# A change to a kernel

A Trainium2 kernel in raw Bass. Each change is traced through the code before it is run; then its result is given, and at the end why.

## The inputs

The reference program's inputs, by name, type and shape:

~~~text
x: float32 [8192, 128]
adj: float32 [8192, 8192]
L0_gnn_gcn_w: float32 [128, 128]
L0_gnn_gcn_b: float32 [128]
L0_gnn_ln_g: float32 [128]
L0_gnn_ln_b: float32 [128]
L0_gnn_w_in: float32 [128, 512]
L0_gnn_conv_w: float32 [256, 4]
L0_gnn_conv_b: float32 [256]
L0_gnn_w_xp: float32 [256, 40]
L0_gnn_w_dt: float32 [8, 256]
L0_gnn_b_dt: float32 [256]
L0_gnn_A_log: float32 [256, 16]
L0_gnn_D_skip: float32 [256]
L0_gnn_w_out: float32 [256, 128]
L0_ffn_W_ih: float32 [512, 128]
L0_ffn_W_hh: float32 [512, 128]
L0_ffn_b_ih: float32 [512]
L0_ffn_b_hh: float32 [512]
L0_ffn_W_lin: float32 [2, 128]
L0_ffn_b_lin: float32 [2]
L0_ffn_fw_att: float32 [1, 128]
L0_ffn_bw_att: float32 [1, 128]
~~~

## The kernel

This version passes the check below. Parts that the changes do not touch are left out, as marked.

~~~python
from contextlib import ExitStack
import numpy as np
import concourse.bass as bass
from concourse import mybir
N = 8192
D = 128
P = 128
CH = 512
NC = N // CH
BLK = N // P
PB = 4
PIECES = BLK // PB
# ... lines 13 to 15 left out
DIRECT = NC - 3
DI = 256
HV = DI // P
DS = 16
TAPS = 4
HALO = TAPS - 1
# ... lines 22 to 24 left out
SEG = 32
WARM = 32
NSEG = N // SEG
SPC = CH // SEG
HS = NSEG // 2
BG = 2
# ... lines 31 to 40 left out
VSIZE = dict(gcn_b=1, ln_g=1, ln_b=1, conv_b=HV, conv_w=HV * TAPS, b_dt=HV, d_skip=HV, fw=1, bw=1,
             a_log=HV * DS, w_lin=2, b_lin=2)
VOFF, _o = {}, 0
for _n, _s in VSIZE.items():
    VOFF[_n] = _o
    _o += _s
VTOT = _o
# ... lines 48 to 53 stand in the diff
POST_STEPS = sum(s[2] == "post" for s in SHARED)
def shared_index(step, k, pre, post):
    if isinstance(k, int):
        before = PRE_STEPS * (min(k, NC + 1) - 1) + POST_STEPS * max(0, k - 3)
    else:
        before = (PRE_STEPS + POST_STEPS) * k - (PRE_STEPS + 3 * POST_STEPS)
    names = [s[0] for s in SHARED if (pre and s[2] == "pre") or (post and s[2] == "post")]
    return before + names.index(step)
# ... lines 62 to 70 left out
def wait(eng, sem, value):
    if not (isinstance(value, int) and value <= 0):
        eng.wait_ge(sem, value)
# ... lines 74 to 83 left out
def build(nc, adj_t, x_rows, x_t, weights, vectors, lstm_bias, out_t):
# ... lines 85 to 88 left out
    xl_dram = nc.dram_tensor("xl_scratch", (NC, P, CH), F32, kind="Internal").ap()
    ctx = ExitStack()
    with ctx:
        def sb(name, shape, dt=F32):
            return ctx.enter_context(nc.sbuf_tensor(name, shape, dt))
        def sem(name):
            return ctx.enter_context(nc.semaphore(name))
        xh = sb("xh", [P, (SEG + 1) * NSEG])
        xn = xh[:, 0:N].rearrange("p (b d) -> p b d", d=D)
        hs = xh[:, :].rearrange("p (t s) -> p t s", s=NSEG)
        ring = sb("ring", [P, RING * PB * CH])
        xls = ring[:, :].rearrange("p (c t) -> p c t", c=NC)
# ... lines 101 to 105 left out
        ones_w = sb("ones_w", [P, P])
# ... lines 107 to 112 left out
        c_two = sb("c_two", [P, CH])
# ... lines 114 to 116 left out
        flag = sb("flag", [1, 1], I32)
        WORK = 29 * 1024 + 128
        work = sb("work", [P, WORK])
        at = [0]
        def carve(n):
            a = at[0]
            at[0] += n
            assert at[0] <= WORK, at[0]
            return work[:, a:a + n]
        def halves(ap):
            return ap.rearrange("p (h t) -> p h t", h=HV)
        W2 = HV * CH
# ... lines 129 to 151 stand in the diff
            return ap.rearrange("p h (t s) -> p h s t", s=SPC)
        sq_rows = work[:, 0:GB * D].rearrange("p (b d) -> p b d", d=D)
        stat = work[:, 4096:4096 + 4 * BLK].rearrange("p (k b) -> p k b", k=4)
# ... lines 155 to 162 stand in the diff
        c_st = tg_c[:, NSEG:2 * NSEG]
# ... lines 164 to 170 stand in the diff
        passes = carve(1)
        wlin = carve(P)
        tie = carve(1)
# ... lines 174 to 184 stand in the diff
            o = WOFF[name]
            return w_sb[:, o + lo:o + (WSIZE[name] if hi is None else hi)]
        def V(name, i=0):
            return v_sb[:, VOFF[name] + i:VOFF[name] + i + 1]
        bank = [ctx.enter_context(nc.psum_tensor(f"bank{i}", [P, CH], F32)) for i in range(8)]
        mixed, shared = bank[0], bank[2]
        da = [bank[1][:, :], bank[7][:, :]]
        y_bank = [bank[0], bank[6]]
        ident = xh[:, CH:CH + P]
        c_sb = [xh[:, (2 + i) * CH:(3 + i) * CH] for i in range(2)]
        b_bank = [bank[3], bank[4]]
# ... lines 196 to 208 stand in the diff
        c_row_in = [sem(f"c_row_in{i}") for i in range(2)]
        c_stored = sem("c_stored")
        row_sum, row_mean, row_centred, row_sq = sems("row_sum row_mean row_centred row_sq")
        row_var, row_ln, row_rstd, xn_ready = sems("row_var row_ln row_rstd xn_ready")
        adj_used, mixed_copied = sems("adj_used mixed_copied")
        shared_written, shared_read = sems("shared_written shared_read")
        squared, ln_ready, rstd_ready, h_ready = sems("squared ln_ready rstd_ready h_ready")
        cen_ready, pool_hc_done = sems("cen_ready pool_hc_done")
        halo_ready, tap_ready, tap_done, u_ready, sz_ready = sems("halo_ready tap_ready tap_done u_ready sz_ready")
        high_ready, r1_ready, mid_rounded, mid_ready, low_ready = sems("high_ready r1_ready mid_rounded mid_ready low_ready")
        pos_dt, exp_dt, one_dt, log_dt = sems("pos_dt exp_dt one_dt log_dt")
        less_dt = sem("less_dt")
        rem_dt, sum_dt, dt_ready, dtu_ready = sems("rem_dt sum_dt dt_ready dtu_ready")
        b_ready, c_ready, da_ready, dbu_done = sems("b_ready c_ready da_ready dbu_done")
        scan_done, state_saved, hc_done, y_added = sems("scan_done state_saved hc_done y_added")
        c_copied, y_summed, ident_ready = sems("c_copied y_summed ident_ready")
        skip_ready, y_skip, y_ready = sems("skip_ready y_skip y_ready")
        y_half_sum, y_half, last_hc = sems("y_half_sum y_half last_hc")
        x1_stored, psq_ready, prstd_ready = sems("x1_stored psq_ready prstd_ready")
        xl_ready, xl_stored, xls_in = sems("xl_ready xl_stored xls_in")
        lstm_init, guess_ready, gates_ready = sems("lstm_init guess_ready gates_ready")
        out_gate_ready, sg_ready, ig_fc_ready = sems("out_gate_ready sg_ready ig_fc_ready")
        cell_ready, tc_ready, hid_ready = sems("cell_ready tc_ready hid_ready")
        agree_ready, agree_sum, flag_ready = sems("agree_ready agree_sum flag_ready")
        flag_seen, check_step = sems("flag_seen check_step")
        logit_ready, wsel_ready, cum_ready, h2_ready = sems("logit_ready wsel_ready cum_ready h2_ready")
        a_ready, e_ready, fin_ready, inc_ready = sems("a_ready e_ready fin_ready inc_ready")
        total_ready, k_ready, x1_in, out_ready, out_done = sems("total_ready k_ready x1_in out_ready out_done")
# ... lines 237 to 251 left out
        def make_xl(eng, ops, k):
            eng.wait_ge(prstd_ready, k - 2)
            if isinstance(k, int) and k - 3 >= DIRECT:
                dest = xls[:, k - 3, :]
                eng.wait_ge(adj_used, PIECES * NC)
            else:
                dest = xlc
                wait(eng, xl_stored, 16 * (k - 3))
            ops.tensor_tensor(out=dest, in0=xd, in1=prs, op=ALU.mult).then_inc(xl_ready, 1)
            if isinstance(k, int) and k - 3 >= DIRECT:
                eng.wait_ge(xl_ready, k - 2)
                ops.memset(xls[0:1, k - 3, :], 1.0).then_inc(xl_one, 1)
        @block.sync
        def _(sp):
            def load_x(g):
                cols = slice(g * GB * D, (g + 1) * GB * D)
# ... lines 268 to 285 stand in the diff
                        if isinstance(k, int) and k == 0:
                            if j + 1 < XG:
                                load_x(j + 1)
                            if j == PIECES - 1:
# ... lines 290 to 295 stand in the diff
            sp.wait_ge(x1_stored, 16 * NC)
            sp.wait_ge(xl_ready, NC)
            sp.dma_start(x1_all, x1_dram.rearrange("c p t -> p c t")).then_inc(x1_in, 16)
            for i in range(NC):
                sp.wait_ge(out_ready, i + 1)
                sp.dma_start(out_t[i], final[:, i, :]).then_inc(out_done, 16)
            sp.wait_ge(out_done, 16 * NC)
        @block.tensor
        def _(pe):
            def fold_bias():
                pe.wait_ge(fold_ready, 6)
                pe.wait_ge(bias_loaded, 16)
                nc.tensor.matmul(shared[:, :], less_first[:, :], W("w_ih"), start=True, stop=False)
                nc.tensor.matmul(shared[:, :], first_row[:, :], bias_rows, start=False, stop=True).then_inc(folded, 1)
                pe.wait_ge(w_ih_ready, 1)
            def step(k, par, adj, pre, scan, post):
                if isinstance(k, int) and k == 1:
                    pe.wait_ge(consts_in, 32)
                    pe.wait_ge(consts_ready, 1)
# ... lines 315 to 317 left out
                def shared_step(name, k=k, pre=pre, post=post):
                    i = shared_index(name, k, pre, post)
                    wait(pe, shared_read, i)
# ... lines 321 to 329 left out
                    elif name in ("xc0", "xc1", "z0", "z1"):
                        b = ("xc0", "xc1", "z0", "z1").index(name)
                        pe.wait_ge(h_ready, k)
                        ins = [(W("w_in", b * P, (b + 1) * P), ht)]
                    elif name == "dbc":
                        pe.wait_ge(u_ready, k)
                        out = shared[0:XPW, :]
                        ins = [(W("w_xp", h * XPW, (h + 1) * XPW), u[1 - par][:, h, :]) for h in range(HV)]
                    elif name in ("dt0", "dt1"):
                        h = int(name[2])
                        o = WOFF["w_dt"] + h * P
                        ins = [(w_sb[0:XPW, o:o + P], dbc[0:XPW, :])]
                    elif name == "out":
                        if k < NC + 2:
                            pe.wait_ge(y_ready, k - 2)
                        ins = [(W("w_out", h * D, (h + 1) * D), yp[:, h, :]) for h in range(HV)]
                    elif name == "pcen":
                        ins = [(cen_w[:, :], x1c)]
                    else:
                        pe.wait_ge(psq_ready, k - 2)
                        ins = [(mean_w[:, :], psq)]
                    for n, (a, b) in enumerate(ins):
                        if name == "out" and k == NC + 2:
                            pe.wait_ge(y_half, n + 1)
                        last = nc.tensor.matmul(out, a, b, start=(n == 0), stop=(n == len(ins) - 1))
                    last.then_inc(shared_written, 1)
# ... lines 356 to 358 left out
                def spread_c(n):
# ... lines 360 to 366 left out
                    elif n >= 2:
                        wait(pe, hc_done, hc_count(cs, n - 2, False))
# ... lines 369 to 371 left out
                def spread_b(s):
                    if s < DS - 2 and scan:
                        wait(pe, dbu_done, DS * cs + (s + 1))
                        spread(b_bank, b_ready, s + 2, s)
                    if s >= DS - 2 and pre:
# ... lines 377 to 382 left out
                        wait(pe, dbu_done, DS * (k - 1) + (n - 1))
# ... lines 384 to 388 left out
                def state_sum(n, c):
# ... lines 390 to 395 left out
                    else:
                        wait_hc(pe, c, n)
                    for h in range(HV):
# ... lines 399 to 404 stand in the diff
                        if now is not None and slot == now + part and (pre if stage == "pre" else post):
                            if name != "pvar" or not pvar_late(k):
                                shared_step(name)
                if pvar_late(k - 1):
                    shared_step("pvar", k - 1, True, True)
                for s in range(16):
                    if scan and not drains(k) and s >= 1:
                        spread_c(s - 1)
                    if drains(k):
# ... lines 414 to 419 stand in the diff
                            wait(pe, mixed_copied, k)
                        r = s % RING
                        if not scan:
                            if isinstance(k, int) and k == 0 and s * PB % GB == 0:
                                pe.wait_ge(xn_ready, s * PB // GB + 1)
                        pe.wait_ge(adj_in[r], 16 * (PIECES // RING) * k + 16 * (s // RING + 1))
                        for b in range(PB):
                            if b == PB // 2:
                                mid_slot(s)
                            j = s * PB + b
                            a = ring[:, (r * PB + b) * CH:(r * PB + b + 1) * CH]
                            last = nc.tensor.matmul(mixed[:, :], xn[:, j, :], a, start=(j == 0), stop=(j == BLK - 1))
# ... lines 432 to 437 stand in the diff
                            state_sum(s - 2, cs)
                if scan and not drains(k):
                    spread_c(DS - 1)
            iterations(step)
# ... lines 442 to 448 stand in the diff
            pe.reg_mov(go_on, 1)
            def inputs(t, b):
                return xls[:, b * (NC // 2):(b + 1) * (NC // 2), bass.ds(t * SPC, SPC)]
            def input_part(t, tau_par, b, alone=False):
                for q in range(3):
                    last = nc.tensor.matmul(cell_gates[b][tau_par][:, q * HS:(q + 1) * HS], W("w_ih", q * D, (q + 1) * D),
# ... lines 455 to 474 stand in the diff
            def two_steps(t, done, first, last_pair, from_zero=False, earlier=None):
# ... lines 476 to 482 stand in the diff
                            input_part(t + e + 1, 1 - e, b)
            def run_steps(begin, done, from_zero=False, earlier=None):
                two_steps(begin, done, True, False, from_zero, earlier)
# ... lines 486 to 496 stand in the diff
            pe.wait_ge(guess_ready, 1)
            with pe.While(lambda: pe.snap(go_on)):
                pn = pe.snap(pass_no)
                run_steps(0, 2 * SEG * pn + 2 * WARM, earlier=SEG * pn)
# ... lines 501 to 507 stand in the diff
                pe.sem_inc(flag_seen, 1)
                pe.reg_load(go_on, flag[0:1, 0:1])
                pe.reg_add(pass_no, pass_no, 1)
        @block.scalar
        def _(act):
            act.dma_start(bias_rows, lstm_bias).then_inc(bias_loaded, 16)
            act.preload_act_table_set(LN_EXP)
            act.wait_ge(consts_ready, 1)
            for g in range(XG):
# ... lines 517 to 522 left out
                nc.scalar.activation(stat[:, 2, blk], stat[:, 1, blk], ACT.Ln,
                                     bias=eps[:, :], scale=1.0 / D).then_inc(row_ln, 1)
# ... lines 525 to 529 left out
            nc.scalar.activation(a_neg[:, :], v_sb[:, o:o + HV * DS], ACT.Exp).then_inc(init_done, 1)
            def step(k, par, adj, pre, scan, post):
                cs, q = k - 2, 1 - par
                def written(name):
                    act.wait_ge(shared_written, shared_index(name, k, pre, post) + 1)
                def pre_part(s):
                    if s == 0:
                        written("gcn")
                        nc.scalar.activation(ht, shared[:, :], ACT.Relu, bias=V("gcn_b")).then_inc(shared_read, 1)
                    if s == 1:
                        written("cen")
                        nc.scalar.activation(sq, shared[:, :], ACT.Square).then_inc(squared, 1)
                        nc.scalar.activation(ht, shared[:, :], ACT.Copy).then_inc(shared_read, 1)
                    if s == 2:
                        written("var")
                        wait(act, xl_ready, k - 3)
                        nc.scalar.activation(rs, shared[:, :], ACT.Ln, bias=eps[:, :]).then_inc(ln_ready, 1)
                        act.wait_ge(ln_ready, k)
                        nc.scalar.activation(shared[:, :], rs, ACT.Exp, scale=-0.5).then_inc(rstd_ready, 1)
# ... lines 549 to 551 left out
                    def tap(i, dest):
                        for h in range(HV):
                            if i == 0:
                                last = nc.scalar.activation(dest[:, h, :], xc[q][:, h, i:i + CH], ACT.Identity,
                                                            bias=V("conv_b", h), scale=V("conv_w", h * TAPS + i))
                            else:
                                last = nc.scalar.activation(dest[:, h, :], xc[q][:, h, i:i + CH], ACT.Copy,
# ... lines 559 to 592 left out
                    if s == 10:
                        for h in range(HV):
                            written(f"dt{h}")
                            nc.scalar.activation(wa[:, h, :], shared[:, :], ACT.Relu, bias=V("b_dt", h)).then_inc(pos_dt, 1)
                            nc.scalar.activation(wb[:, h, :], shared[:, :], ACT.Abs, bias=V("b_dt", h)).then_inc(shared_read, 1)
                    if s == 11:
                        act.wait_ge(shared_read, shared_index("dt1", k, pre, post) + 1)
# ... lines 600 to 606 left out
                    if s == 12:
                        act.wait_ge(r1_ready, k)
                        nc.scalar.activation(bc_mid[:, :], r1[0:PARTS * BC, :], ACT.Copy).then_inc(mid_rounded, 1)
                        act.wait_ge(mid_rounded, k)
                        nc.scalar.activation(bc_parts[q][BC:2 * BC, :], bc_mid[BC:2 * BC, :], ACT.Copy).then_inc(mid_ready, 1)
                def post_part(s):
                    if s == 0:
                        for h in range(HV):
                            last = nc.scalar.activation(yv[:, h, :], u[q][:, h, :], ACT.Copy, scale=V("d_skip", h))
                        last.then_inc(skip_ready, 1)
                    if s == 13:
                        act.wait_ge(shared_read, shared_index("out", k, pre, post) + 1)
                        act.dma_start(x1_dram[k - 3], x1c).then_inc(x1_stored, 16)
                        wait(act, xl_ready, k - 3)
                        written("pcen")
                        nc.scalar.activation(psq, shared[:, :], ACT.Square).then_inc(psq_ready, 1)
                        nc.scalar.activation(xd, shared[:, :], ACT.Copy).then_inc(shared_read, 1)
                    if s == 14 and not pvar_late(k):
                        post_deviation(k, pre, post)
                def post_deviation(k, pre, post, parts=(0, 1)):
                    i = shared_index("pvar", k, pre, post)
                    if 0 in parts:
                        act.wait_ge(shared_written, i + 1)
                        nc.scalar.activation(prs, shared[:, :], ACT.Ln, bias=eps[:, :]).then_inc(shared_read, 1)
                    if 1 in parts:
                        act.wait_ge(shared_read, i + 1)
                        nc.scalar.activation(prs, prs, ACT.Exp, scale=-0.5).then_inc(prstd_ready, 1)
                def copy_c(n):
                    act.wait_ge(c_ready, c_spreads(cs, n))
# ... lines 636 to 641 stand in the diff
                    act.wait_ge(c_stored, 16 * (cs + 1))
                    wait(act, pool_hc_done, hc_count(cs, n, True) - 2)
                    act.dma_start(c_rows[b], c_dram[cs, n:n + 1, :].broadcast_to([P, CH])).then_inc(c_row_in[b], 16)
                def save_state(c, n):
                    act.wait_ge(scan_done, HV * DS * c + HV * (n + 1))
                    nc.scalar.activation(hstate[:, HV * n:HV * n + HV], hb[n % 2][:, :, CH - 1],
                                         ACT.Copy).then_inc(state_saved, 1)
                for s in range(16):
                    if scan and s >= 1 and drains(k):
                        copy_c(s - 1)
                    if pre and s == 0:
                        act.wait_ge(adj_used, PIECES * k)
                        nc.scalar.activation(m1, mixed[:, :], ACT.Copy).then_inc(mixed_copied, 1)
                    if k == 1 and s == 0:
                        act.wait_ge(folded, 1)
                        nc.scalar.activation(W("w_ih"), shared[:, :], ACT.Copy).then_inc(w_ih_ready, 1)
                    if s == 0 and pvar_late(k - 1):
                        post_deviation(k - 1, True, True, (0,))
                    if scan:
                        if s == 0:
                            act.wait_ge(dt_ready, cs + 1)
                        for h in range(HV):
                            wait(act, scan_done, HV * DS * cs + (HV * (s - 1) + h + 1))
                            nc.scalar.activation(da[h], dt[par][:, h, :], ACT.Exp,
                                                 scale=a_neg[:, h * DS + s:h * DS + s + 1]).then_inc(da_ready, 1)
                        if s > 0:
# ... lines 668 to 673 stand in the diff
                        load_c(C_LOAD[s])
                    if pre:
# ... lines 676 to 681 stand in the diff
            act.preload_act_table_set("sigmoid_and_others")
            act.wait_ge(lstm_init, 2)
            pass_no = act.alloc_register("act_pass")
# ... lines 685 to 691 stand in the diff
                    nc.scalar.activation(tg_c_half[:, b, 0, :], g[:, 2 * HS:3 * HS], ACT.Tanh)
# ... lines 693 to 716 stand in the diff
                act.sem_inc(flag_seen, 1)
                act.reg_load(go_on, flag[0:1, 0:1])
                act.reg_add(pass_no, pass_no, 1)
        @block.gpsimd
        def _(pool):
            nc.gpsimd.memset(cen_w[:, :], -1.0 / D).then_inc(cen_ready, 1)
            pool.wait_ge(cen_ready, 1)
            nc.gpsimd.affine_select(out=cen_w[:, :], in_=cen_w[:, :], compare_op=ALU.not_equal, fill=1.0 - 1.0 / D, base=0,
# ... lines 725 to 743 left out
            def step(k, par, adj, pre, scan, post):
                cs, q = k - 2, 1 - par
                def add_tap(s):
                    i = s - 4
                    pool.wait_ge(tap_ready, TAPS * (k - 1) + (i + 1))
                    if i > 1:
                        pool.wait_ge(tap_done, HALO * (k - 1) + (i - 1))
# ... lines 751 to 776 left out
                def make_dtu():
                    pool.wait_ge(dt_ready, k)
                    nc.gpsimd.tensor_tensor(out=dtu[q], in0=dt[q], in1=u[q], op=ALU.mult).then_inc(dtu_ready, 1)
                def post_part(s):
                    if s == 0 and not drains(k):
                        pool.wait_ge(y_added, (DS - 1) * (k - 2))
                        pool.wait_ge(skip_ready, k - 2)
                        nc.gpsimd.tensor_tensor(out=yv, in0=yv, in1=acc, op=ALU.add).then_inc(y_skip, 1)
# ... lines 785 to 787 left out
                def gate_y():
                    pool.wait_ge(y_skip, k - 2)
                    pool.wait_ge(sz_ready, k - 2)
                    nc.gpsimd.tensor_tensor(out=by_step(yp), in0=by_token(yv), in1=by_token(sz[q]), op=ALU.mult).then_inc(y_ready, 1)
# ... lines 792 to 799 left out
                def make_hc(n):
# ... lines 801 to 808 left out
                    pool.wait_ge(scan_done, HV * DS * cs + HV * (n + 1))
                    if drains(k):
                        if n < 2:
                            pool.wait_ge(y_added, (DS - 1) * (NC - 2))
                        wait(pool, y_summed, DS * (cs - (NC - 2)) + (n - 1))
                    elif n >= 2:
                        pool.wait_ge(y_added, (DS - 1) * cs + max(n - 2, 1))
                    else:
# ... lines 817 to 825 stand in the diff
                    pool.wait_ge(ident_ready, 1)
                    nc.gpsimd.affine_select(out=ident, in_=ident, compare_op=ALU.not_equal, fill=1.0, base=0,
                                            pattern=[[-1, P]], channel_multiplier=1).then_inc(ident_ready, 1)
                if drains(k) and pvar_late(k - 1):
                    make_xl(pool, nc.gpsimd, k - 1)
                for s in range(16):
                    if post and s == 0:
# ... lines 833 to 839 left out
                    if post and drains(k) and k < NC + 2 and s == (2 if k == NC else 3):
                        gate_y()
                    if pre and drains(k) and planned(k, s, "pre") == 13:
# ... lines 843 to 848 left out
                    if pre and not drains(k) and s == 13:
# ... lines 850 to 854 left out
                if post and drains(k) and k < NC + 2:
# ... lines 856 to 863 left out
            with pool.While(lambda: pool.snap(go_on)):
                pn = pool.snap(pass_no)
# ... lines 866 to 876 left out
        def _(dve):
# ... lines 878 to 913 left out
            def step(k, par, adj, pre, scan, post):
# ... lines 915 to 930 left out
                def finish_y():
# ... lines 932 to 935 left out
                    else:
                        dve.wait_ge(y_summed, DS * (k - NC))
                        for h in range(HV):
                            last = nc.vector.tensor_tensor(out=yv[:, h, :], in0=yv[:, h, :], in1=y_bank[h][:, :], op=ALU.add)
# ... lines 940 to 987 left out
                for s in range(16):
# ... lines 989 to 998 left out
                    for h in range(HV):
                        dve.wait_ge(da_ready, HV * DS * cs + (HV * s + h + 1))
                        if h == 0:
                            dve.wait_ge(dbu_done, DS * cs + s + 1)
                            wait(dve, state_saved, DS * cs + (s - 1))
                            wait_hc(dve, cs, s - 2)
                        nc.vector.tensor_tensor_scan(hb[s % 2][:, h, :], da[h], dbu[s % 2][:, h, :],
                                                     hstate[:, HV * s + h:HV * s + h + 1],
                                                     ALU.mult, ALU.add).then_inc(scan_done, 1)
# ... lines 1008 to 1019 left out
            def cell_step(t, done, between=None):
                for b in range(2):
                    seg = slice(b * HS, (b + 1) * HS)
                    dve.wait_ge(sg_ready, done + b + 1)
                    nc.vector.tensor_tensor(out=ig_fc[b].rearrange("p (k s) -> p k s", k=2),
                                            in0=sg[b][:, 0:2 * HS].rearrange("p (k s) -> p k s", k=2),
                                            in1=tg_c_half[:, b], op=ALU.mult).then_inc(ig_fc_ready, 1)
                    dve.wait_ge(ig_fc_ready, done + b + 1)
                    nc.vector.tensor_tensor(out=c_st[:, seg], in0=ig_fc[b][:, 0:HS], in1=ig_fc[b][:, HS:2 * HS],
                                            op=ALU.add).then_inc(cell_ready, 1)
                    if between is not None:
                        between[2 * b]()
                    dve.wait_ge(tc_ready, done + b + 1)
                    nc.vector.tensor_tensor(out=hs[:, t + 1, seg], in0=sg[b][:, 2 * HS:3 * HS], in1=tc[b],
                                            op=ALU.mult).then_inc(hid_ready, 1)
                    if between is not None:
                        between[2 * b + 1]()
            with dve.Fori(SEG - WARM, SEG) as t:
                cell_step(t, 2 * t - 2 * (SEG - WARM))
            dve.wait_ge(hid_ready, 2 * WARM)
            nc.vector.tensor_copy(hs[:, 0, 1:NSEG], hs[:, SEG, 0:NSEG - 1])
# ... lines 1041 to 1046 stand in the diff
                pn = dve.snap(pass_no)
                hid_base = 2 * SEG * pn + 2 * WARM
                done = SEG * pn
                def select(u, q):
                    dve.wait_ge(logit_ready, done + u + 1)
                    nc.vector.scalar_tensor_tensor(out=wsel[q], in0=l_bank[q][:, 0:NSEG], scalar=tie, in1=hs[:, u + 1, :],
                                                   op0=ALU.is_gt, op1=ALU.mult).then_inc(wsel_ready, 1)
                def accumulate(u, q):
                    dve.wait_ge(wsel_ready, done + u + 3)
                    nc.vector.tensor_tensor(out=cum[q], in0=cum[1 - q], in1=wsel[q], op=ALU.add).then_inc(cum_ready, 1)
                def own_term(u, q):
                    cols = bass.ds(u * SPC, SPC)
                    dve.wait_ge(a_ready, done + u + 3)
                    nc.vector.scalar_tensor_tensor(out=final[:, :, cols], in0=by_chunk_seg(wsel[q]), scalar=negfw,
                                                   in1=final[:, :, cols], op0=ALU.mult, op1=ALU.add).then_inc(e_ready, 1)
                def sum_term(u, q):
                    cols = bass.ds(u * SPC, SPC)
                    dve.wait_ge(e_ready, done + u + 1)
                    dve.wait_ge(cum_ready, SEG * pn + pn + u + 2)
# ... lines 1066 to 1069 left out
                base = checks * pn + links_before
                k = [0]
                def then(ins):
                    k[0] += 1
                    ins.then_inc(check_step, 1)
                    dve.wait_ge(check_step, base + k[0])
                nc.vector.memset(cum[1], 0.0).then_inc(cum_ready, 1)
# ... lines 1077 to 1083 left out
                dve.wait_ge(hid_ready, hid_base + 2 * SEG)
                E = NSEG - 1
                nc.vector.tensor_tensor(out=diff[:, E:2 * E], in0=c_st[:, 0:E], in1=c_in[:, 1:NSEG], op=ALU.subtract)
                then(nc.vector.tensor_tensor(out=diff[:, 0:E], in0=hs[:, SEG, 0:E], in1=hs[:, 0, 1:NSEG], op=ALU.subtract))
                then(nc.vector.tensor_tensor(out=diff, in0=diff, in1=diff, op=ALU.mult))
                nc.vector.tensor_tensor(out=diff[:, E:2 * E], in0=diff[:, E:2 * E], in1=c_tol, op=ALU.is_le)
                then(nc.vector.tensor_scalar(diff[:, 0:E], diff[:, 0:E], TOL * TOL, None, ALU.is_le))
                nc.vector.reduce_sum(agree, diff, axis=AX.X).then_inc(agree_ready, 1)
                nc.vector.tensor_copy(hs[:, 0, 1:NSEG], hs[:, SEG, 0:E])
                then(nc.vector.tensor_scalar(passes, passes, 1.0, None, ALU.add))
                nc.vector.tensor_scalar(alive, passes, float(NSEG), None, ALU.is_lt)
# ... lines 1095 to 1101 stand in the diff
                        part()
                nc.vector.tensor_tensor_scan(inc[:, 1:1 + NSEG], cum[1], cum[1], inc[:, 0:1], ALU.add,
                                             ALU.bypass).then_inc(inc_ready, 1)
                dve.wait_ge(inc_ready, pn + 1)
                nc.vector.tensor_tensor(out=bw_total, in0=inc[:, NSEG:1 + NSEG], in1=V("bw"), op=ALU.mult).then_inc(total_ready, 1)
                dve.wait_ge(total_ready, pn + 1)
                nc.vector.tensor_scalar(k_seg, inc[:, 0:NSEG], fwbw, bw_total, ALU.mult, ALU.add).then_inc(k_ready, 1)
                dve.wait_ge(k_ready, pn + 1)
                dve.wait_ge(fin_ready, SEG * pn + SEG)
                dve.wait_ge(flag_ready, pn + 1)
# ... lines 1112 to 1156 left out
~~~

## The check

Each version is built for the chip and then run in the instruction-level simulator with its race detector on. The run must end, and the outputs must be finite and agree with the reference within bounds. A version can fail by a data race, a semaphore race, a deadlock, NaN or inf, wrong values, a read of memory that it has not written, or a refusal by the build. The simulator fills memory that was never written with NaN and refuses most reads of bytes that still belong to an earlier tile.

## Change 1, to the kernel above

~~~diff
--- before.py
+++ after.py
@@ -48,6 +48,7 @@
 SHARED = [("gcn", 0.5, "pre"), ("cen", 1, "pre"), ("var", 2, "pre"), ("xc0", 4, "pre"), ("xc1", 4.5, "pre"),
           ("z0", 5.5, "pre"), ("z1", 6.5, "pre"), ("dbc", 9, "pre"), ("dt0", 10, "pre"), ("dt1", 10.5, "pre"),
           ("out", 11.5, "post"), ("pcen", 12.5, "post"), ("pvar", 13.5, "post")]
+O_SHARED = 9
 POOL_HC = (1, 3, 8, 10)
 C_LOAD = {0: 1, 2: 3, 6: 8, 8: 10}
 PRE_STEPS = sum(s[2] == "pre" for s in SHARED)
@@ -129,23 +130,26 @@
         dbu = [halves(carve(W2)) for _ in range(2)]
         hb = [halves(carve(W2)) for _ in range(2)]
         hc = [halves(carve(W2)) for _ in range(2)]
-        xc = [halves(carve(HV * (HALO + CH + 1))) for _ in range(2)]
         u = [halves(carve(W2)) for _ in range(2)]
         sz = [halves(carve(W2)) for _ in range(2)]
-        dt = [halves(carve(W2)) for _ in range(2)]
-        dtu = [halves(carve(W2)) for _ in range(2)]
+        dt, dtu = [None, halves(carve(W2))], [None, halves(carve(W2))]
+        yv = halves(carve(W2))
+        yp = halves(carve(W2))
+        sq, rs = carve(CH), carve(CH)
+        xt = [carve(CH) for _ in range(2)]
+        late_only = at[0]
+        x1c, xd = carve(CH), carve(CH)
+        xlc = carve(CH)
+        c_rows = [carve(CH), c_two[:, :]]
+        scanned = at[0]
+        dt[0], dtu[0] = halves(carve(W2)), halves(carve(W2))
         acc = halves(carve(W2))
-        yv = halves(carve(W2))
         pre_only = at[0]
         wa, wb, wc, wd = (halves(carve(W2)) for _ in range(4))
-        m1, ht, sq, rs = (carve(CH) for _ in range(4))
+        m1, ht = (carve(CH) for _ in range(2))
         dbc, r1 = carve(CH), carve(CH)
-        xt = [carve(CH) for _ in range(2)]
-        x1c, xd = carve(CH), carve(CH)
+        xc = [halves(carve(HV * (HALO + CH + 1))) for _ in range(2)]
         psq, prs = sq, rs
-        yp = halves(carve(W2))
-        xlc = carve(CH)
-        c_rows = [carve(CH), c_two[:, :]]
         def by_token(ap):
             return ap.rearrange("p h (s t) -> p h s t", s=SPC)
         def by_step(ap):
@@ -155,8 +159,13 @@
         at[0] = 0
         x1_all = carve(N).rearrange("p (c t) -> p c t", c=NC)
         final = carve(N).rearrange("p (c t) -> p c t", c=NC)
-        assert at[0] <= pre_only
-        at[0] = pre_only
+        assert at[0] <= late_only
+        at[0] = late_only
+        wsel = [carve(NSEG) for _ in range(2)]
+        cum = [carve(NSEG) for _ in range(2)]
+        diff = carve(2 * NSEG)[:, 0:2 * (NSEG - 1)]
+        h2 = [carve(NSEG) for _ in range(2)]
+        assert at[0] == scanned
         c_in = carve(NSEG)
         tg_c = carve(2 * NSEG)
         tg_c_half = tg_c.rearrange("p (k b s) -> p b k s", k=2, b=2)
@@ -164,7 +173,6 @@
         sg = [carve(3 * HS) for _ in range(2)]
         ig_fc = [carve(2 * HS) for _ in range(2)]
         tc = [carve(HS) for _ in range(2)]
-        diff = carve(2 * (NSEG - 1))
         c_tol = carve(NSEG - 1)
         agree = carve(1)
         alive = carve(1)
@@ -174,11 +182,11 @@
         bw_total = carve(1)
         negfw = carve(1)
         fwbw = carve(1)
-        wsel = [carve(NSEG) for _ in range(2)]
-        cum = [carve(NSEG) for _ in range(2)]
-        h2 = [carve(NSEG) for _ in range(2)]
         inc = carve(1 + NSEG)
-        k_seg = carve(NSEG)
+        assert at[0] <= pre_only
+        k_seg = c_two[:, 0:NSEG]
+        at[0] = pre_only
+        o_in = [carve(N // BG).rearrange("p (c t) -> p c t", c=NC // BG) for _ in range(BG)]
         def by_chunk_seg(ap):
             return ap.rearrange("p (c s) -> p c s", s=SPC)
         def W(name, lo=0, hi=None):
@@ -196,13 +204,15 @@
         c_bank = [bank[5], bank[6]]
         cell_gates = [[bank[0], bank[1]], [bank[2], bank[3]]]
         out_gate = [bank[4], bank[5]]
-        count_ps = bank[4]
         l_bank = [bank[6], bank[7]]
+        count_ps = bank[6][:, NSEG:NSEG + 1]
+        o_bank = [bank[2]] * O_SHARED + [bank[i] for i in (7, 1, 3, 7, 6, 7, 6)]
         def sems(names):
             return [sem(n) for n in names.split()]
         consts_in, bias_loaded = sems("consts_in bias_loaded")
         consts_ready, sel_ready, init_done, fold_ready = sems("consts_ready sel_ready init_done fold_ready")
-        folded, w_ih_ready, xl_one = sems("folded w_ih_ready xl_one")
+        folded, w_ih_ready, xl_one, ones_stored = sems("folded w_ih_ready xl_one ones_stored")
+        o_made, o_saved, o_placed = sems("o_made o_saved o_placed")
         x_in = [sem(f"x_in{i}") for i in range(XG)]
         adj_in = [sem(f"adj_in{i}") for i in range(RING)]
         xt_in = [sem(f"xt_in{i}") for i in range(2)]
@@ -268,18 +278,22 @@
                 sp.dma_start(xh[:, cols], x_rows[:, cols]).then_inc(x_in[g], 16)
             load_x(0)
             def step(k, par, adj, pre, scan, post):
+                if k == 2:
+                    sp.wait_ge(consts_ready, 1)
+                    sp.dma_start(xl_dram[0:DIRECT, 0, :].rearrange("c (r d) -> c r d", d=P),
+                                 ones_w[0:DIRECT, :].unsqueeze(1).broadcast_to([DIRECT, CH // P, P])).then_inc(ones_stored, 16)
                 if post:
                     wait(sp, x1_stored, 16 * (k - 4))
                     sp.dma_start(xt[1 - par], x_t[k - 3]).then_inc(xt_in[1 - par], 16)
                 if isinstance(k, int) and k == NC:
                     sp.wait_ge(xl_ready, k - 3)
-                    sp.dma_start(xl_dram[k - 4], xlc).then_inc(xl_stored, 16)
+                    sp.dma_start(xl_dram[k - 4, 1:P, :], xlc[1:P, :]).then_inc(xl_stored, 16)
                 if adj:
                     for j in range(PIECES):
                         r = j % RING
                         if j == 6 and not (isinstance(k, int) and k < 4):
                             sp.wait_ge(xl_ready, k - 3)
-                            sp.dma_start(xl_dram[k - 4], xlc).then_inc(xl_stored, 16)
+                            sp.dma_start(xl_dram[k - 4, 1:P, :], xlc[1:P, :]).then_inc(xl_stored, 16)
                         wait(sp, adj_used, PIECES * k + (j - RING + 1))
                         sp.dma_start(ring[:, r * PB * CH:(r + 1) * PB * CH],
                                      adj_t[k, :, j * PB * CH:(j + 1) * PB * CH]).then_inc(adj_in[r], 16)
@@ -290,6 +304,7 @@
                                 sp.dma_start(w_sb[:, :], weights).then_inc(consts_in, 16)
                                 sp.dma_start(v_sb[:, :], vectors).then_inc(consts_in, 16)
             iterations(step)
+            sp.wait_ge(ones_stored, 16)
             sp.wait_ge(adj_used, PIECES * NC)
             sp.wait_ge(xl_stored, 16 * DIRECT)
             sp.dma_start(xls[:, 0:DIRECT, :], xl_dram[0:DIRECT].rearrange("c p t -> p c t")).then_inc(xls_in, 16)
@@ -399,6 +414,19 @@
                         last = nc.tensor.matmul(y_bank[h][:, :], ident, hc[n % 2][:, h, :], start=(n == 0),
                                                 stop=(n == DS - 1))
                     last.then_inc(y_summed, 1)
+                def o_input(c):
+                    if c < O_SHARED:
+                        pe.wait_ge(xls_in, 16)
+                        pe.wait_ge(shared_read, shared_index("out", k, pre, post))
+                        wait(pe, o_saved, c)
+                    else:
+                        if c >= DIRECT:
+                            pe.wait_ge(xl_one, c - DIRECT + 1)
+                        if c < O_SHARED + 2:
+                            pe.wait_ge(scan_done, HV * DS * NC)
+                        if c >= O_SHARED + 3:
+                            pe.wait_ge(o_saved, c - (3 if c < NC - 3 else 2))
+                    nc.tensor.matmul(o_bank[c][:, :], W("w_ih", 3 * D, 4 * D), xls[:, c, :], start=True, stop=True).then_inc(o_made, 1)
                 def shared_steps(s, part):
                     for name, slot, stage in SHARED:
                         now = planned(k, s, stage)
@@ -414,6 +442,15 @@
                         spread_b(s)
                         if scan:
                             spread_c(s)
+                    if k == NC + 2 and s == 0:
+                        o_input(O_SHARED)
+                    if k == NC + 2 and s == 2:
+                        o_input(O_SHARED + 1)
+                        o_input(O_SHARED + 2)
+                    if k == NC + 2 and s == 12:
+                        o_input(O_SHARED + 3)
+                    if k == NC + 2 and s == 14:
+                        o_input(O_SHARED + 4)
                     shared_steps(s, 0)
                     if adj:
                         if s == 0:
@@ -432,6 +469,8 @@
                         last.then_inc(adj_used, 1)
                     else:
                         mid_slot(s)
+                        if k == NC + 1 and 2 <= s < 2 + O_SHARED:
+                            o_input(s - 2)
                         if s < 2 and drains(k - 1):
                             state_sum(DS - 2 + s, cs - 1)
                         if scan and s >= 2:
@@ -442,7 +481,6 @@
             pe.wait_ge(lstm_init, 2)
             pe.wait_ge(w_ih_ready, 1)
             pe.wait_ge(xls_in, 16)
-            pe.wait_ge(xl_one, 1)
             pass_no = pe.alloc_register("pe_pass")
             go_on = pe.alloc_register("pe_go")
             pe.reg_mov(pass_no, 0)
@@ -455,20 +493,25 @@
                                             inputs(t, b), start=(q == 0), stop=alone and q == 2, skip_group_check=True)
                 if alone:
                     last.then_inc(gates_ready, 1)
-            def out_part(t, b, alone=False):
-                last = nc.tensor.matmul(out_gate[b][:, 0:HS], W("w_ih", 3 * D, 4 * D), inputs(t, b), start=True, stop=alone)
-                if not alone:
-                    last = nc.tensor.matmul(out_gate[b][:, 0:HS], W("w_hh", 3 * D, 4 * D), hs[:, t, b * HS:(b + 1) * HS],
-                                            start=False, stop=True)
-                last.then_inc(out_gate_ready, 1)
-            def hidden_part(t, tau_par, b, done):
-                wait(pe, hid_ready, done)
+            def o_alone(t, b):
+                nc.tensor.matmul(out_gate[b][:, 0:HS], W("w_ih", 3 * D, 4 * D), inputs(t, b), start=True,
+                                 stop=True).then_inc(out_gate_ready, 1)
+            def out_part(t, b, placed):
+                pe.wait_ge(o_placed, placed)
+                nc.tensor.matmul(out_gate[b][:, 0:HS], W("w_hh", 3 * D, 4 * D), hs[:, t, b * HS:(b + 1) * HS],
+                                 start=False, stop=True, skip_group_check=True).then_inc(out_gate_ready, 1)
+            def o_late(c):
+                pe.wait_ge(o_saved, c - 2)
+                nc.tensor.matmul(o_bank[c][:, :], W("w_ih", 3 * D, 4 * D), xls[:, c, :], start=True, stop=True).then_inc(o_made, 1)
+            def hidden_part(t, tau_par, b, done, first=False):
+                if not first:
+                    pe.wait_ge(hid_ready, done)
                 for q in range(3):
                     last = nc.tensor.matmul(cell_gates[b][tau_par][:, q * HS:(q + 1) * HS], W("w_hh", q * D, (q + 1) * D),
                                             hs[:, t, b * HS:(b + 1) * HS],
                                             start=False, stop=(q == 2), skip_group_check=True)
                 last.then_inc(gates_ready, 1)
-                out_part(t, b)
+                out_part(t, b, done)
             def logits(u, q, earlier):
                 pe.wait_ge(wsel_ready, earlier + u + 1)
                 nc.tensor.matmul(l_bank[q][:, 0:NSEG], wlin, hs[:, u + 1, :], start=True, stop=True).then_inc(logit_ready, 1)
@@ -476,7 +519,7 @@
                 for e in range(2):
                     for b in range(2):
                         if not (from_zero and e == 0):
-                            hidden_part(t + e, e, b, 0 if first and e == 0 else done + 2 * (t + e) + (b - 1))
+                            hidden_part(t + e, e, b, done + 2 * (t + e) + (b - 1), first and e == 0)
                         if earlier is not None and b == 1 and not (first and e == 0):
                             logits(t + (e - 1), 1 - e, earlier)
                         if not (last_pair and e == 1):
@@ -486,11 +529,17 @@
                 with pe.Fori(begin + 2, SEG - 3, 2) as t:
                     two_steps(t, done, False, False, False, earlier)
                 two_steps(SEG - 2, done, False, True, False, earlier)
+            pe.wait_ge(o_saved, O_SHARED + 3)
             for b in range(2):
-                if b == 1:
-                    pe.wait_ge(xl_one, 1 + NC - DIRECT)
-                input_part(SEG - WARM, 0, b, True)
-                out_part(SEG - WARM, b, True)
+                if b == 0:
+                    input_part(SEG - WARM, 0, b, True)
+                    o_alone(SEG - WARM, b)
+                    o_late(NC - 2)
+                else:
+                    pe.wait_ge(xl_one, NC - DIRECT)
+                    input_part(SEG - WARM, 0, b, True)
+                    o_alone(SEG - WARM, b)
+                    o_late(NC - 1)
             run_steps(SEG - WARM, -2 * (SEG - WARM), from_zero=True)
             for b in range(2):
                 input_part(0, 0, b)
@@ -501,7 +550,7 @@
                 pe.wait_ge(hid_ready, 2 * SEG * pn + 2 * (WARM + SEG))
                 logits(SEG - 1, 1, SEG * pn)
                 pe.wait_ge(agree_ready, pn + 1)
-                nc.tensor.matmul(count_ps[:, 0:1], ones_w[:, :], agree, start=True, stop=True).then_inc(agree_sum, 1)
+                nc.tensor.matmul(count_ps, ones_w[:, :], agree, start=True, stop=True).then_inc(agree_sum, 1)
                 for b in range(2):
                     input_part(0, 0, b)
                 pe.wait_ge(flag_ready, pn + 1)
@@ -636,6 +685,12 @@
                     act.wait_ge(adj_used, PIECES * NC)
                     wait_hc(act, cs, n - 2)
                     nc.scalar.activation(c_sb[n % 2], c_bank[0][:, :], ACT.Copy).then_inc(c_copied, 1)
+                def save_o(c):
+                    act.wait_ge(o_made, c + 1)
+                    if c == 0:
+                        act.wait_ge(dtu_ready, NC)
+                        act.wait_ge(c_stored, 16 * NC)
+                    nc.scalar.activation(o_in[c // (NC // BG)][:, c % (NC // BG), :], o_bank[c][:, :], ACT.Copy).then_inc(o_saved, 1)
                 def load_c(n):
                     i = POOL_HC.index(n)
                     b = (len(POOL_HC) * par + i) % 2
@@ -668,6 +723,8 @@
                             save_state(cs, s - 1)
                         elif not (isinstance(k, int) and k == 2):
                             save_state(cs - 1, DS - 1)
+                    if k == NC + 1 and 3 <= s < 3 + O_SHARED:
+                        save_o(s - 3)
                     if s == 0 and pvar_late(k - 1):
                         post_deviation(k - 1, True, True, (1,))
                     if scan and not drains(k) and s in C_LOAD:
@@ -676,6 +733,11 @@
                         pre_part(planned(k, s, "pre"))
                     if post:
                         post_part(planned(k, s, "post"))
+                    if k == NC + 2 and s == 1:
+                        for c in range(O_SHARED, O_SHARED + 3):
+                            save_o(c)
+                    if k == NC + 2 and s in (14, 15):
+                        save_o(O_SHARED + 3 + s - 14)
                 if scan and k == NC:
                     copy_c(DS - 1)
             iterations(step)
@@ -685,7 +747,12 @@
             go_on = act.alloc_register("act_go")
             act.reg_mov(pass_no, 0)
             act.reg_mov(go_on, 1)
-            def cell_step(t, e, done):
+            def save_o_late(c):
+                act.wait_ge(o_made, c + 1)
+                nc.scalar.activation(o_in[1][:, c - NC // BG, :], o_bank[c][:, :], ACT.Copy).then_inc(o_saved, 1)
+            def place_o(t, b):
+                nc.scalar.activation(out_gate[b][:, 0:HS], o_in[b][:, :, bass.ds(t * SPC, SPC)], ACT.Copy).then_inc(o_placed, 1)
+            def cell_step(t, e, done, following, opening=False):
                 for b in range(2):
                     act.wait_ge(gates_ready, done + b + 1)
                     g = cell_gates[b][e]
@@ -693,24 +760,39 @@
                     nc.scalar.activation(sg[b][:, 0:2 * HS], g[:, 0:2 * HS], ACT.Sigmoid).then_inc(sg_ready, 1)
                     act.wait_ge(out_gate_ready, done + b + 1)
                     nc.scalar.activation(sg[b][:, 2 * HS:3 * HS], out_gate[b][:, 0:HS], ACT.Sigmoid)
+                    if opening:
+                        if b == 1:
+                            save_o_late(NC - 2)
+                            save_o_late(NC - 1)
+                        act.wait_ge(o_saved, NC // BG if b == 0 else NC)
+                    place_o(following, b)
                     act.wait_ge(cell_ready, done + b + 1)
                     nc.scalar.activation(tc[b], c_st[:, b * HS:(b + 1) * HS], ACT.Tanh).then_inc(tc_ready, 1)
             def double(u, q, earlier):
                 act.wait_ge(a_ready, earlier + u + 1)
                 nc.scalar.activation(h2[q], hs[:, u + 1, :], ACT.Copy, scale=2.0).then_inc(h2_ready, 1)
-            with act.Fori(SEG - WARM, SEG - 1, 2) as t:
+            assert WARM == SEG
+            cell_step(0, 0, 0, 1, True)
+            cell_step(1, 1, 2, 2)
+            with act.Fori(2, SEG - 3, 2) as t:
                 for e in range(2):
-                    cell_step(t + e, e, 2 * (t + e) - 2 * (SEG - WARM))
+                    cell_step(t + e, e, 2 * (t + e), t + (e + 1))
+            cell_step(SEG - 2, 0, 2 * (SEG - 2), SEG - 1)
+            cell_step(SEG - 1, 1, 2 * (SEG - 1), 0)
             with act.While(lambda: act.snap(go_on)):
                 pn = act.snap(pass_no)
                 base = 2 * SEG * pn + 2 * WARM
-                cell_step(0, 0, base)
-                cell_step(1, 1, base + 2)
+                cell_step(0, 0, base, 1)
+                cell_step(1, 1, base + 2, 2)
                 double(0, 0, SEG * pn)
-                with act.Fori(2, SEG - 1, 2) as t:
+                with act.Fori(2, SEG - 3, 2) as t:
                     for e in range(2):
-                        cell_step(t + e, e, base + 2 * (t + e))
+                        cell_step(t + e, e, base + 2 * (t + e), t + (e + 1))
                         double(t + (e - 1), 1 - e, SEG * pn)
+                for e in range(2):
+                    t = SEG - 2 + e
+                    cell_step(t, e, base + 2 * t, (t + 1) % SEG)
+                    double(t - 1, 1 - e, SEG * pn)
                 act.wait_ge(hid_ready, base + 2 * SEG)
                 double(SEG - 1, 1, SEG * pn)
                 act.wait_ge(flag_ready, pn + 1)
@@ -817,9 +899,6 @@
                         wait(pool, y_added, (DS - 1) * cs + (n - 1))
                     nc.gpsimd.tensor_tensor(out=hc[n % 2], in0=hb[n % 2], in1=c.unsqueeze(1).broadcast_to([P, HV, CH]),
                                             op=ALU.mult).then_inc(pool_hc_done, 1)
-                if isinstance(k, int) and k == NC + 1:
-                    pool.wait_ge(xls_in, 16)
-                    nc.gpsimd.memset(xls[0:1, 0:DIRECT, :], 1.0).then_inc(xl_one, 1)
                 if drains(k) and k == NC:
                     pool.wait_ge(adj_used, PIECES * NC)
                     nc.gpsimd.memset(ident, 0.0).then_inc(ident_ready, 1)
@@ -1041,6 +1120,7 @@
             link(nc.vector.tensor_copy(c_in[:, 1:NSEG], c_st[:, 0:NSEG - 1]))
             nc.vector.tensor_copy(c_st, c_in).then_inc(guess_ready, 1)
             dve.sem_inc(wsel_ready, 2)
+            dve.wait_ge(x1_stored, 16 * NC)
             dve.wait_ge(guess_ready, 1)
             links_before = n[0]
             with dve.While(lambda: dve.snap(go_on)):
@@ -1095,7 +1175,7 @@
                 then(nc.vector.tensor_copy(c_in[:, 1:NSEG], c_st[:, 0:E]))
                 nc.vector.tensor_copy(c_st, c_in)
                 dve.wait_ge(agree_sum, pn + 1)
-                nc.vector.scalar_tensor_tensor(out=flag[:, :], in0=count_ps[0:1, 0:1], scalar=float(2 * E * P),
+                nc.vector.scalar_tensor_tensor(out=flag[:, :], in0=count_ps[0:1, :], scalar=float(2 * E * P),
                                                in1=alive[0:1, :], op0=ALU.is_lt, op1=ALU.mult).then_inc(flag_ready, 1)
                 for last in (SEG - 2, SEG - 1):
                     for part in side(last, last % 2):
~~~

### Trace

1. Hunks in order.
   - `O_SHARED = 9` is added.
   - The carve order of `work` changes: `dt[0]`, `dtu[0]` and `acc` now lie just below `pre_only`, `xc` moves above it, and the LSTM tiles and new `o_in` overlay them.
   - `k_seg` moves to `c_two`, and `count_ps` moves from bank 4 to bank 6, column 256.
   - `o_bank` and the semaphores `ones_stored`, `o_made`, `o_saved`, `o_placed` are new.
   - SP writes row 0 of `xl_dram` from `ones_w` and stores only rows 1 to 127 of `xlc`. The Pool memset of `xls` row 0 is removed.
   - PE gains `o_input`, `o_alone`, `o_late`, and `out_part` waits on `o_placed`.
   - ACT gains `save_o`, `save_o_late`, `place_o`, and its warm loop is unrolled at the ends.
   - DVE gains a wait on `x1_stored` and reads the new `count_ps`.

2. Does the space fit? With W2 = 1024: `dbu`, `hb`, `hc` end at 6144, `u`, `sz` at 10240, `dt[1]`, `dtu[1]` at 12288, `yv`, `yp` at 14336, `sq`, `rs` at 15360, `xt` at 16384. So `late_only` = 16384 = 2N, and the first assert holds. `x1c`, `xd`, `xlc`, `c_rows[0]` end at 18432. `wsel`, `cum`, `diff`, `h2` take 4 × 512 and reach 18432 = `scanned`. `pre_only` is 21504. The LSTM tiles are about 2960 floats of the 3072 between. Then 4096 + 1024 + 1024 + 2064 ends at 29712, which is 114840 bytes below the 115200 that remain under WORK = 29824 by 448 bytes in all; correction: 29712 × 4 = 118848 bytes against 29824 × 4 = 119296, so 448 bytes are spare. `o_in` ends at 21504 + 8192 = 29696. It fits.

3. Can the late tiles overwrite live data? `x1c` is read by ACT's store, and `dve.wait_ge(x1_stored, 16 * NC)` stands before the DVE loop. `xlc` is read by SP's stores; SP waits `xl_stored` 16·DIRECT before `xls_in`, and PE waits `xls_in`. `dt[0]` last serves k = 16, because k = 17 uses `dt[1]`. `o_in` overlays `wa`..`xc`; `save_o(0)` waits `dtu_ready` NC and `c_stored` 16·NC. Some readers stand in left-out lines, so this closes only as far as printed.

4. Row of ones: `ones_stored` is awaited before SP loads `xls[:, 0:DIRECT]`, and the stores of rows 1:P do not touch row 0. `ones_w` holds 1.0, since the flag compares the count with 2·E·P. With the memset gone, `xl_one` has three increments from `make_xl`, for chunks 13, 14, 15, and the last wait is NC − DIRECT = 3. The counts agree.

5. Is the placement count right? In the warm phase `cell_step(0,…,1,True)` places step 1: b = 0 gives `o_placed` 1, b = 1 gives 2. PE at t = 1 waits 2·1 + b − 1 = 1, 2. The last, `cell_step(31,…,0)`, gives 63, 64; the first trip of pass 0 waits 64 + b − 1 = 63, 64. These match. The matmul with `start=False` adds onto ACT-written data. The Trainium skill's PSUM page says ScalarE writes leave the written-bits alone and the add happens where the bit is set; `o_alone` set them for columns 0:HS of banks 4 and 5. This closes.

6. `o_saved` counts: `save_o(0..8)` gives 9 at k = 17. At k = 18, `save_o(9..11)` gives 12, s = 14 gives 13 (c = 12), s = 15 gives 14 (c = 13). The late ones give 15 and 16. ACT's waits 8 and 16 in `opening` agree. So "chunk c is saved" means `o_saved` ≥ c + 1; the shared branch's `wait(pe, o_saved, c)` follows that rule.

7. Bank reuse. `[bank[i] for i in (7, 1, 3, 7, 6, 7, 6)]` gives c = 9:7, 10:1, 11:3, 12:7, 13:6, 14:7, 15:6. Thus c = 12 must wait for save 9 (`o_saved` ≥ 10), c = 14 for save 12 (≥ 13), c = 15 for save 13 (≥ 14). The code: `o_saved, c - (3 if c < NC - 3 else 2)` at c = 12 gives 9; `o_late` waits `c - 2`, which gives 12 and 13. Each is one short.

8. Does another wait cover c = 14? PE before it: `lstm_init` 2, `w_ih_ready`, `xls_in`, then `o_saved` 12 (`O_SHARED + 3`), then bank 0 gates and bank 4, then `o_late(14)` into bank 7. `save_o(12)` reads bank 7 on ACT at s = 14 of k = 18, and its only signal is `o_saved` 13. An order through ACT's `prstd_ready` is conceivable only if that activation comes after s = 14; the planning lines are left out.

9. Does another wait cover c = 15? PE waits `xl_one` 3 and `o_saved` 13 and writes bank 6, while `save_o(13)` reads bank 6 as ACT's last instruction of k = 18, after `post_part`. Anything ACT signalled earlier, `prstd_ready` included, precedes that read. ACT's next signals come only in `cell_step`, which PE has not awaited here. So nothing printed orders the matmul's write after ACT's read. The Trainium skill's PSUM page says a TensorE write and a ScalarE read on one bank and quadrant together raise a collision, with no arbitration.

10. Remaining places. `o_late(14)` also reads `xls[:, 14, :]` with only `xl_one` ≥ 1 awaited printed on PE (from `o_input(13)`); the row-0 memset of chunk 14 gives `xl_one` 2, awaited only in the b = 1 branch. That is a second unordered pair unless `lstm_init` covers it, which left-out lines decide. `count_ps` in bank 6 is written after `agree_ready`, and DVE then stands at `agree_sum`, so its `select` reads do not meet it. No cycle shows: SP issues `xls_in` after `xl_stored` 208, fed by chunk 12 at k = 16, and only work up to k = 16 stands before it.

11. Weighing. Space, counts and placement hold. The certain fault is the one-short wait in `o_late`: PE writes bank 6 (and bank 7) while `save_o(13)` (and `save_o(12)`) may still read it. Step 7's c = 12 wait and step 10's `xl_one` are further races of the same kind. They are met before any wrong value is compared. The forecast is a data race on a PSUM bank.

Verdict before the run: it fails with a data race (chance of passing: 6 in 100).

### Result

The version failed with a data race.

~~~text
PsumBankConflict: PSUM bank conflict (core 0): Activation READ(bank2) and the earlier PE WRITE(bank2) both use PSUM bank 2, partitions 0-31, and nothing orders them: the earlier instruction is PE instruction #1769 and engine Activation is only synchronized with PE instructions through #1763.
Prior Instruction I-3619 :  PE Matmult out=[dt.float32@bank2_set:[[512, 128], [1, 512]]] in=[dt.float32@work_set+13824:[[29824, 128], [1, 512]], dt.float32@w_sb_set+1232:[[2384, 128], [1, 128]]] start_tensor_calc=False stop_tensor_calc=True tile_size=(128, 128) tile_position=(0, 0)  update:S[shared_written]++1
Current Instruction I-7215 : ACT Activation wait:S[o_made]>=9 out=[dt.float32@work_set+25600:[[29824, 128], [1, 512]]] in=[dt.float32@bank2_set:[[512, 128], [1, 512]], 0, 1, 0] func=ActivationFunctionType.Copy  update:S[o_saved]++1
~~~

## Trying a fix

The message names ACT's `save_o(8)`, waiting `o_made` 9, and PE #1769. Its input work+13824 is `yp` (13312) plus 512, so it is the second `out` matmul, likely at k = NC + 1, s = 11. PE issues `o_input(8)` at s = 10 into bank 2, then `out` into that bank. `out` waits `shared_read` and `y_ready`, but `save_o` raises only `o_saved`. The change lent bank 2 to nine chunks without protecting its next user. That `out` must wait for `o_saved` 9; a wait there leaves the other shared steps alone. The same slip stands in chunks 12, 14 and 15, which need `o_saved` 10, 13 and 14 but await 9, 12 and 13. `o_late(14)` also lacks a wait for its row of ones.

~~~diff
--- before.py
+++ after.py
@@ -356,4 +356,6 @@
                         ins = [(w_sb[0:XPW, o:o + P], dbc[0:XPW, :])]
                     elif name == "out":
+                        if k == NC + 1:
+                            pe.wait_ge(o_saved, O_SHARED)
                         if k < NC + 2:
                             pe.wait_ge(y_ready, k - 2)
@@ -426,5 +428,5 @@
                             pe.wait_ge(scan_done, HV * DS * NC)
                         if c >= O_SHARED + 3:
-                            pe.wait_ge(o_saved, c - (3 if c < NC - 3 else 2))
+                            pe.wait_ge(o_saved, c - 2)
                     nc.tensor.matmul(o_bank[c][:, :], W("w_ih", 3 * D, 4 * D), xls[:, c, :], start=True, stop=True).then_inc(o_made, 1)
                 def shared_steps(s, part):
@@ -502,5 +504,6 @@
                                  start=False, stop=True, skip_group_check=True).then_inc(out_gate_ready, 1)
             def o_late(c):
-                pe.wait_ge(o_saved, c - 2)
+                pe.wait_ge(xl_one, NC - DIRECT)
+                pe.wait_ge(o_saved, c - 1)
                 nc.tensor.matmul(o_bank[c][:, :], W("w_ih", 3 * D, 4 * D), xls[:, c, :], start=True, stop=True).then_inc(o_made, 1)
             def hidden_part(t, tau_par, b, done, first=False):
~~~

`out` now follows the ninth save, and each later reuse of banks 7 and 6 follows the save that empties it. ACT reaches `save_o(8)` at s = 11 after scan 10, whose inputs PE issues before `out`, so no cycle shows. The late waits of 13 and 14 rest on ACT's last two saves, already fed by `o_made` 13 and 14. The three `xl_one` increments need nothing from the LSTM part. Left-out readers under `o_in` and the new LSTM tiles remain the main risk. Chance of passing: 77 in 100.

The patched version failed with a data race.

~~~text
RaceCondition: Single-core race (core 0)
WRITE(bank4) without proper synchronization with prior op READ(bank4) which is Activation instruction #1594, but this WRITE is only synchronized with Activation instructions through #1589.
Prior Instruction I-7299 : ACT Activation wait:S[out_gate_ready]>=1 out=[dt.float32@work_set+19456:[[29824, 128], [1, 128]]] in=[dt.float32@bank4_set:[[512, 128], [1, 128]], 0, 1, 0] func=ActivationFunctionType.Sigmoid 
Current Instruction I-7301 : ACT Activation wait:S[o_saved]>=8 out=[dt.float32@bank4_set:[[512, 128], [1, 128]]] in=[dt.float32@work_set+21520:[[29824, 128], [512, 8], [1, 16]], 0, 1, 0] func=ActivationFunctionType.Copy  update:S[o_placed]++1
~~~

### A second try, on top of the first

The first try's fault is gone: no bank 2 conflict is left and the run reaches the LSTM, where a fault that it hid shows. ACT #1594 is `cell_step`'s output-gate `Sigmoid`, reading bank 4 after `out_gate_ready` 1, with no increment of its own. The current instruction is `place_o(1, 0)`: it reads work+21520, that is 21504 plus SPC = 16, and writes the same 128 columns after `o_saved` 8. That count only covers saves, so ACT is synchronized with itself through #1589. The change put `place_o` behind the read with nothing between. `cell_ready` would not do, since it follows `sg_ready`, raised by the earlier `Sigmoid`. The read can be given its own completion count, awaited before `place_o`. One wait in `cell_step` serves both halves, the warm phase and every pass.

~~~diff
--- before.py
+++ after.py
@@ -213,5 +213,5 @@
         consts_ready, sel_ready, init_done, fold_ready = sems("consts_ready sel_ready init_done fold_ready")
         folded, w_ih_ready, xl_one, ones_stored = sems("folded w_ih_ready xl_one ones_stored")
-        o_made, o_saved, o_placed = sems("o_made o_saved o_placed")
+        o_made, o_saved, o_placed, o_gate_read = sems("o_made o_saved o_placed o_gate_read")
         x_in = [sem(f"x_in{i}") for i in range(XG)]
         adj_in = [sem(f"adj_in{i}") for i in range(RING)]
@@ -763,5 +763,6 @@
                     nc.scalar.activation(sg[b][:, 0:2 * HS], g[:, 0:2 * HS], ACT.Sigmoid).then_inc(sg_ready, 1)
                     act.wait_ge(out_gate_ready, done + b + 1)
-                    nc.scalar.activation(sg[b][:, 2 * HS:3 * HS], out_gate[b][:, 0:HS], ACT.Sigmoid)
+                    nc.scalar.activation(sg[b][:, 2 * HS:3 * HS], out_gate[b][:, 0:HS],
+                                         ACT.Sigmoid).then_inc(o_gate_read, 1)
                     if opening:
                         if b == 1:
@@ -769,4 +770,5 @@
                             save_o_late(NC - 1)
                         act.wait_ge(o_saved, NC // BG if b == 0 else NC)
+                    act.wait_ge(o_gate_read, done + b + 1)
                     place_o(following, b)
                     act.wait_ge(cell_ready, done + b + 1)
~~~

The new count rises once per half step, as `sg_ready` does, so `done + b + 1` fits the opening steps, the loops and every pass. ACT waits only for its own earlier read, so no cycle arises. One semaphore more is used, and the left-out names are assumed to leave room. The remaining risk is a further hidden race around the overlaid tiles, the late saves, or the shared bank 6 in the check of the passes. Chance of passing: 76 in 100.

The patched version passed the check.

The pass confirms both waits: `out` behind the ninth save, and `place_o` behind its own bank's gate read; it was not run on a chip. The patch cures both faults. Try 2's "That count only covers saves, so" draws a wrong link: `o_saved` 8 is `save_o(7)`, at k = 17, so #1589 comes from another wait. `o_late(14)` now awaits three rows of ones. The other late waits are proven by no run alone.

## Why change 1 failed

The rule that decides the first fault is in the code's semaphores: a bank handed from one user to the next needs the next write to be ordered after the last read, by that read's count or by a chain of waits that follows it. In the old protocol each step on `shared` waits for the earlier steps' `shared_read`, and the bias fold has its own hand-back, `w_ih_ready`.

The second fault has the same rule within one engine. The race detector takes program order on ACT as no order between a read and a later overwrite of the same bytes, so an awaited count that is raised only after the read completes, or an explicit drain, must stand between them. Before the change PE alone wrote the output gate's bank, after its wait on `hid_ready`, which follows `tc_ready` and so ACT's read.

A chip could be harmed by the first: "out" may overwrite chunk 8 before it is copied, and the Trainium skill's PSUM page says a TensorE write beside a ScalarE read in one bank and quadrant collides without arbitration. For the second, the run shows only that the check demands the order; it does not show that a chip would go wrong there.

The trace in hindsight. The forecast was right, but by a wrong cause: steps 7 to 11 blamed banks 6 and 7, while the first message names bank 2.

Step 11 calls "the one-short wait in `o_late`" the certain fault; the pair reported comes earlier, at k = 17. Step 6 checked `wait(pe, o_saved, c)` between chunks, and step 7 listed banks only from c = 9, so nobody asked who writes bank 2 after chunk 8. Step 5 matched the placement counts between ACT and PE, but did not ask what separates ACT's own gate read from the placement that overwrites it; the second message shows that nothing did. So step 11's "Space, counts and placement hold" is false for the placement, and for the counts it contradicts step 7.

The waits that step 7 counts are nonetheless one short: 9 for 10 at c = 12, and 12 and 13 for 13 and 14. Neither message tests them or the `xl_one` wait doubted in step 10. The patched version mends them all, so its pass does not show whether any of them was a race. Steps 3, 8 and 10 rested partly on left-out lines.

To carry over. When a change lends a shared PSUM bank to a new producer and reader with their own semaphore, check that the bank's next old writer is ordered after the last new read, not only that the new users wait for each other. Ask the same where reader and next writer are one engine.
